# A change to a kernel

A Trainium2 kernel in Tile for eight cores. Each change is traced through the code before it is run; then its result is given, and at the end why.

## The inputs

From the reference program:

~~~python
kernel_name = 'mk_macaron_d1_jaxref_r8_2306fb'
~~~

The reference program's inputs, by name, type and shape, before any split over the cores:

~~~text
L0_attn_x: bfloat16 [1, 1024, 256]
L0_attn_w_qkv: bfloat16 [256, 768]
L0_attn_w_g: bfloat16 [256, 256]
L0_attn_w_proj: bfloat16 [256, 256]
L0_attn_gn_weight: bfloat16 [256]
L0_attn_gn_bias: bfloat16 [256]
L0_ffn_gate_w: bfloat16 [256, 768]
L0_ffn_up_w: bfloat16 [256, 768]
L0_ffn_down_w: bfloat16 [768, 256]
L0_ffn_gate_scale: bfloat16 [768]
L0_ffn_up_scale: bfloat16 [768]
L0_ffn_down_scale: bfloat16 [256]
~~~

## The kernel

This version passes the check below.

~~~python
import ml_dtypes
import numpy as np
import concourse.bass as bass
import concourse.tile as tile
from concourse import mybir
F32 = mybir.dt.float32
BF16 = mybir.dt.bfloat16
FP16 = mybir.dt.float16
I16 = mybir.dt.int16
ACTF = mybir.ActivationFunctionType
ALU = mybir.AluOpType
AX = mybir.AxisListType
EPS = 1e-5
GROUPS = [list(range(8))]
def input_shard_spec():
    return {"L0_attn_x": (None, ("core_a", "core_b", "hbm"), None)}
def _core_tables():
    C, H, D, T = 256, 16, 16, 1024
    d = np.arange(C)
    j = d // 2
    dim_scale = (2.0 * j + 0.4 * C) / (1.4 * C)
    inv_freq = 1.0 / 10000.0 ** (2.0 * j / C)
    pos = np.arange(T, dtype=np.float64)
    scale = dim_scale[:, None] ** (pos[None, :] / 512.0)
    ang = inv_freq[:, None] * pos[None, :]
    gamma = 1.0 - 2.0 ** (-5.0 - (d // D))
    dec = gamma[:, None] ** pos[None, :]
    sgn = np.where(d % 2 == 0, -1.0, 1.0)[:, None]
    cos, sin = np.cos(ang) * scale, np.sin(ang) * scale * sgn
    qf, kf = dec * D ** -0.5, 1.0 / dec
    tab = np.stack([np.stack([cos * qf, cos * kf]), np.stack([sin * qf, sin * kf])])
    tab = tab.reshape(2, 2, 2, 128, 8, 128).transpose(4, 3, 0, 1, 2, 5)
    tab = np.ascontiguousarray(tab.reshape(8 * 128, 1024)).astype(ml_dtypes.bfloat16)
    small = np.zeros((8, 128, 10), np.float32)
    for r in range(8):
        small[r, :, :r] = 1.0
    p = np.arange(128)
    small[:, :, 8] = ((p // 16) % 2 == 0)[None]
    small[:, :, 9] = ((p // 16) % 2 == 1)[None]
    return tab, small.reshape(8 * 128, 10)
def _consts():
    p = np.arange(128)
    ident = np.eye(128)
    causal = (p[:, None] <= p[None, :]).astype(np.float64)
    same = (p[:, None] // 16 == p[None, :] // 16).astype(np.float64)
    return np.concatenate([ident, causal, same / 16.0, same], axis=1).astype(ml_dtypes.bfloat16)
def kernel(tc, ins, outs):
    nc = tc.nc
    out = outs[0]
    x = ins["L0_attn_x"]
    pid = nc.sync.partition_id()
    tab_np, small_np = _core_tables()
    tab_d = nc.inline_tensor(tab_np, name="xpos_tab")
    small_d = nc.inline_tensor(small_np, name="core_small")
    const_d = nc.inline_tensor(_consts(), name="const_mats")
    with (
        tc.sbuf_pool(name="sb", bufs=1) as sb,
        tc.psum_pool(name="ps", bufs=8) as ps,
    ):
        def bank(shape, dt=F32, name="bank"):
            return ps.tile(shape, dt, tag="b", name=name)
        x_sb = sb.tile([128, 256], BF16, name="x_sb")
        nc.sync.dma_start(out=x_sb[:], in_=x[0])
        cst = sb.tile([128, 4, 128], BF16, name="cst")
        nc.scalar.dma_start(out=cst[:], in_=const_d[:, :].rearrange("p (a b) -> p a b", a=4))
        ident, causal, blk16, blk1 = (cst[:, i, :] for i in range(4))
        wg_r = sb.tile([128, 2, 768], BF16, name="wg_r")
        wu_r = sb.tile([128, 2, 768], BF16, name="wu_r")
        wd_r = sb.tile([128, 6, 256], BF16, name="wd_r")
        gview = ins["L0_ffn_gate_w"][:, :].rearrange("(k p) i -> p k i", p=128)
        uview = ins["L0_ffn_up_w"][:, :].rearrange("(k p) i -> p k i", p=128)
        for h in range(2):
            s = slice(h * 384, (h + 1) * 384)
            nc.sync.dma_start(out=wg_r[:, :, s], in_=gview[:, :, s])
            nc.sync.dma_start(out=wu_r[:, :, s], in_=uview[:, :, s])
        vec = sb.tile([16, 128], BF16, name="vec")
        for nm, a, n in (
            ("L0_ffn_gate_scale", 0, 6),
            ("L0_ffn_up_scale", 6, 6),
            ("L0_attn_gn_weight", 12, 2),
            ("L0_attn_gn_bias", 14, 2),
        ):
            nc.gpsimd.dma_start(out=vec[a:a + n, :], in_=ins[nm][:].rearrange("(a b) -> a b", b=128))
        nc.sync.dma_start(out=wd_r[:], in_=ins["L0_ffn_down_w"][:, :].rearrange("(k p) o -> p k o", p=128))
        ds_b = sb.tile([128, 256], BF16, name="ds_b")
        nc.gpsimd.dma_start(out=ds_b[:], in_=ins["L0_ffn_down_scale"][:].unsqueeze(0).broadcast_to([128, 256]))
        wqkv = sb.tile([128, 2, 768], BF16, name="wqkv")
        nc.sync.dma_start(out=wqkv[:], in_=ins["L0_attn_w_qkv"][:, :].rearrange("(k p) i -> p k i", p=128))
        wgt = sb.tile([128, 2, 256], BF16, name="wgt")
        nc.sync.dma_start(out=wgt[:], in_=ins["L0_attn_w_g"][:, :].rearrange("(k p) i -> p k i", p=128))
        wpr = sb.tile([128, 2, 256], BF16, name="wpr")
        nc.sync.dma_start(out=wpr[:], in_=ins["L0_attn_w_proj"][:, :].rearrange("(k p) i -> p k i", p=128))
        tab = sb.tile([128, 2, 4, 128], BF16, name="tab")
        nc.sync.dma_start(
            out=tab[:], in_=tab_d[bass.ds(pid * 128, 128), :].rearrange("p (c a t) -> p c a t", c=2, a=4)
        )
        small = sb.tile([128, 10], F32, name="small")
        nc.sync.dma_start(out=small[:], in_=small_d[bass.ds(pid * 128, 128), :])
        mhalf = sb.tile([128, 1], F32, name="mhalf")
        nc.gpsimd.memset(mhalf[:], -0.5)
        epst = sb.tile([128, 1], F32, name="epst")
        nc.gpsimd.memset(epst[:], EPS)
        v_eo = sb.tile([128, 2, 256], BF16, name="v_eo")
        nc.gpsimd.memset(v_eo[:], 0.0)
        identf = sb.tile([128, 128], F32, name="identf")
        nc.gpsimd.tensor_copy(identf[:], ident)
        def quant(dst, src, shape, nm):
            h = sb.tile(shape, FP16, name=nm)
            nc.vector.tensor_scalar(h[:], src, 2.0 ** -8 * (1 + 2.0 ** -13), None, ALU.mult)
            hi = h[:].bitcast(I16)
            big = 1.5 * 2.0 ** 30
            nc.vector.tensor_scalar(hi, hi, big, big, ALU.add, ALU.subtract)
            nc.vector.tensor_scalar(dst, h[:], 256.0, None, ALU.mult)
        wg_q = sb.tile([128, 2, 768], BF16, name="wg_q")
        wu_q = sb.tile([128, 2, 768], BF16, name="wu_q")
        wd_q = sb.tile([128, 6, 256], BF16, name="wd_q")
        for h in range(2):
            s = slice(h * 384, (h + 1) * 384)
            quant(wg_q[:, :, s], wg_r[:, :, s], [128, 2, 384], f"qg{h}")
            quant(wu_q[:, :, s], wu_r[:, :, s], [128, 2, 384], f"qu{h}")
        quant(wd_q[:], wd_r[:], [128, 6, 256], "qd")
        wds = sb.tile([128, 6, 256], BF16, name="wds")
        dsh = sb.tile([128, 256], BF16, name="dsh")
        nc.gpsimd.tensor_scalar(dsh[:], ds_b[:], 0.5, None, ALU.mult)
        nc.vector.tensor_mul(wds[:], wd_q[:], dsh[:].unsqueeze(1).broadcast_to([128, 6, 256]))
        vps = bank([128, 16], BF16, name="vps")
        nc.tensor.transpose(vps[:], vec[:], ident[:16, :16])
        vecs = sb.tile([128, 16], F32, name="vecs")
        nc.vector.tensor_copy(vecs[:], vps[:])
        wsw = sb.tile([128, 2, 512], BF16, name="wsw")
        for k in range(2):
            src = wqkv[:, k, 0:512].rearrange("p (a two) -> p a two", two=2)
            dst = wsw[:, k, :].rearrange("p (a two) -> p a two", two=2)
            for e in range(2):
                nc.gpsimd.tensor_copy(dst[:, :, e], src[:, :, 1 - e])
        wvc = sb.tile([128, 2, 256], BF16, name="wvc")
        wvs = sb.tile([128, 32], F32, name="wvs")
        wvview = wqkv[:, :, 512:768].rearrange("p k (h d) -> p k h d", d=16)
        nc.vector.tensor_reduce(wvs[:].rearrange("p (k h) -> p k h", k=2), wvview, op=ALU.add, axis=AX.X)
        wvm = sb.tile([128, 32], F32, name="wvm")
        nc.vector.tensor_scalar(wvm[:], wvs[:], 1.0 / 16, None, ALU.mult)
        for k in range(2):
            nc.vector.tensor_sub(
                wvc[:, k, :].rearrange("p (h d) -> p h d", d=16),
                wvview[:, k],
                wvm[:, 16 * k:16 * k + 16].unsqueeze(2).broadcast_to([128, 16, 16]),
            )
        def layernorm_T(src, nm):
            st = sb.tile([128, 6], F32, name=nm + "st")
            nc.vector.bn_stats(st[:], src)
            mv = sb.tile([128, 2], F32, name=nm + "mv")
            nc.vector.bn_aggr(mv[:], st[:])
            ve = sb.tile([128, 1], F32, name=nm + "ve")
            nc.vector.tensor_scalar(ve[:], mv[:, 1:2], EPS, None, ALU.add)
            rs = sb.tile([128, 1], F32, name=nm + "rs")
            nc.gpsimd.tensor_tensor(rs[:], ve[:], mhalf[:], op=ALU.pow)
            xc = sb.tile([128, 256], BF16, name=nm + "xc")
            nc.vector.tensor_scalar(xc[:], src, mv[:, 0:1], None, ALU.subtract)
            dg = sb.tile([128, 128], BF16, name=nm + "dg")
            nc.vector.tensor_scalar(dg[:], ident, rs[:], None, ALU.mult)
            tp = bank([128, 2, 128], name=nm + "tp")
            xT = sb.tile([128, 2, 128], BF16, name=nm + "xT")
            for m in range(2):
                nc.tensor.matmul(tp[:, m, :], lhsT=xc[:, m * 128:(m + 1) * 128], rhs=dg[:], start=True, stop=True)
            nc.vector.tensor_copy(xT[:], tp[:])
            return xT
        def ffn(xT, resid, resid_ident, nm):
            acc = bank([128, 256], name=nm + "acc")
            nc.tensor.matmul(acc[:], lhsT=resid_ident, rhs=resid, start=True, stop=False)
            fT = sb.tile([128, 6, 128], BF16, name=nm + "fT")
            sg = sb.tile([128, 6, 128], BF16, name=nm + "sg")
            for i in range(6):
                c = slice(i * 128, (i + 1) * 128)
                pg = bank([128, 128], name=nm + f"pg{i}")
                for k in range(2):
                    nc.tensor.matmul(pg[:], lhsT=wg_q[:, k, c], rhs=xT[:, k, :], start=k == 0, stop=k == 1)
                nc.scalar.activation(sg[:, i, :], pg[:], ACTF.Silu, scale=vecs[:, i:i + 1])
                pu = bank([128, 128], name=nm + f"pu{i}")
                for k in range(2):
                    nc.tensor.matmul(pu[:], lhsT=wu_q[:, k, c], rhs=xT[:, k, :], start=k == 0, stop=k == 1)
                nc.vector.scalar_tensor_tensor(
                    fT[:, i, :], pu[:], vecs[:, 6 + i:7 + i], sg[:, i, :], op0=ALU.mult, op1=ALU.mult
                )
            for i in range(6):
                nc.tensor.matmul(acc[:], lhsT=fT[:, i, :], rhs=wds[:, i, :], start=False, stop=i == 5)
            return acc
        xT1 = layernorm_T(x_sb[:], "l1")
        acc1 = ffn(xT1, x_sb[:], ident, "f1")
        x1 = sb.tile([128, 256], F32, name="x1")
        nc.scalar.copy(x1[:], acc1[:])
        xT2 = layernorm_T(acc1[:], "l2")
        pl = bank([128, 4, 128], name="pl")
        sw = bank([128, 4, 128], name="sw")
        for a in range(4):
            c = slice(a * 128, (a + 1) * 128)
            for k in range(2):
                nc.tensor.matmul(pl[:, a, :], lhsT=wqkv[:, k, c], rhs=xT2[:, k, :], start=k == 0, stop=k == 1)
        for a in range(4):
            c = slice(a * 128, (a + 1) * 128)
            for k in range(2):
                nc.tensor.matmul(sw[:, a, :], lhsT=wsw[:, k, c], rhs=xT2[:, k, :], start=k == 0, stop=k == 1)
        vp = bank([128, 256], name="vp")
        for k in range(2):
            nc.tensor.matmul(vp[:], lhsT=xT2[:, k, :], rhs=wvc[:, k, :], start=k == 0, stop=k == 1)
        gp = bank([128, 2, 128], name="gp")
        for a in range(2):
            for k in range(2):
                nc.tensor.matmul(
                    gp[:, a, :], lhsT=wgt[:, k, a * 128:(a + 1) * 128], rhs=xT2[:, k, :], start=k == 0, stop=k == 1
                )
        sgt = sb.tile([128, 2, 128], BF16, name="sgt")
        nc.scalar.activation(sgt[:], gp[:], ACTF.Silu)
        vpv = vp[:].rearrange("p (i e d) -> p i e d", e=2, d=16)
        for e in range(2):
            nc.scalar.copy(v_eo[:, e, :].rearrange("p (i e d) -> p i e d", e=2, d=16)[:, :, e, :], vpv[:, :, e, :])
        t1 = sb.tile([128, 4, 128], BF16, name="t1")
        t2 = sb.tile([128, 4, 128], BF16, name="t2")
        qk = sb.tile([128, 4, 128], BF16, name="qk")
        nc.vector.tensor_mul(t1[:], pl[:], tab[:, 0])
        nc.vector.tensor_mul(t2[:], sw[:], tab[:, 1])
        nc.vector.tensor_add(qk[:], t1[:], t2[:])
        ktp = bank([128, 2, 128], BF16, name="ktp")
        for m in range(2):
            nc.tensor.transpose(ktp[:, m, :], qk[:, 2 + m, :], ident)
        kr = sb.tile([128, 2, 128], BF16, name="kr")
        nc.vector.tensor_copy(kr[:], ktp[:])
        up = bank([128, 2, 128], name="up")
        for m in range(2):
            for e in range(2):
                nc.tensor.matmul(
                    up[:, m, :], lhsT=kr[:, m, :], rhs=v_eo[:, e, m * 128:(m + 1) * 128], start=e == 0, stop=e == 1
                )
        ub = sb.tile([128, 2, 128], BF16, name="ub")
        nc.vector.tensor_mul(ub[:], up[:], blk1.unsqueeze(1).broadcast_to([128, 2, 128]))
        allu = sb.tile([128, 8, 256], BF16, name="allu")
        with tc.collective(replica_groups=GROUPS, shared_outs=[allu[:]], sems=1) as cc:
            (recv,) = cc.sems
            inc = cc.remote_dma_broadcast_einops(
                allu[:], ub[:].rearrange("p m d -> p (m d)"), remote_sem=recv, repeat="R p f -> S p R f"
            )
            cc.wait_inc(recv, inc, acquire=[allu[:]])
        qeo = sb.tile([128, 2, 2, 128], BF16, name="qeo")
        for e in range(2):
            nc.vector.tensor_scalar(qeo[:, :, e, :], qk[:, 0:2, :], small[:, 8 + e:9 + e], None, ALU.mult)
        qc = sb.tile([128, 7, 2, 128], BF16, name="qc")
        for c in range(7):
            nc.vector.tensor_scalar(qc[:, c], qk[:, 0:2, :], small[:, c:c + 1], None, ALU.mult)
        scm = []
        for i in range(4):
            r = slice(32 * i, 32 * i + 32)
            sc = bank([128, 4, 128], name=f"sc{i}")
            for m in range(2):
                nc.tensor.matmul(
                    sc[:, 2 * m:2 * m + 2, :], lhsT=qk[r, 2 + m, :], rhs=qeo[r, m, :, :], start=True, stop=True
                )
            sm = sb.tile([128, 4, 128], BF16, name=f"scm{i}")
            nc.vector.tensor_mul(sm[:], sc[:], causal.unsqueeze(1).broadcast_to([128, 4, 128]))
            scm.append(sm)
        ys = [bank([128, 128], name=f"y{m}") for m in range(2)]
        for m in range(2):
            for i in range(4):
                for e in range(2):
                    nc.tensor.matmul(
                        ys[m][32 * i:32 * i + 32, :],
                        lhsT=v_eo[:, e, m * 128 + 32 * i:m * 128 + 32 * i + 32],
                        rhs=scm[i][:, 2 * m + e, :],
                        start=e == 0,
                        stop=False,
                    )
            for c in range(7):
                nc.tensor.matmul(
                    ys[m][:], lhsT=allu[:, c, m * 128:(m + 1) * 128], rhs=qc[:, c, m, :], start=False, stop=c == 6
                )
        ysq = sb.tile([128, 2, 128], BF16, name="ysq")
        for m in range(2):
            nc.scalar.activation(ysq[:, m, :], ys[m][:], ACTF.Square)
        var = bank([128, 2, 128], name="var")
        nc.tensor.matmul(var[:], lhsT=blk16, rhs=ysq[:], start=True, stop=True)
        lnv = sb.tile([128, 2, 128], F32, name="lnv")
        nc.scalar.activation(lnv[:], var[:], ACTF.Ln, bias=epst[:])
        rsg = sb.tile([128, 2, 128], BF16, name="rsg")
        nc.scalar.activation(rsg[:], lnv[:], ACTF.Exp, scale=-0.5)
        og = sb.tile([128, 2, 128], BF16, name="og")
        for m in range(2):
            a = sb.tile([128, 128], BF16, name=f"gn_a{m}")
            nc.vector.tensor_mul(a[:], ys[m][:], rsg[:, m, :])
            b = sb.tile([128, 128], BF16, name=f"gn_b{m}")
            nc.vector.tensor_scalar(b[:], a[:], vecs[:, 12 + m:13 + m], vecs[:, 14 + m:15 + m], ALU.mult, ALU.add)
            nc.vector.tensor_mul(og[:, m, :], b[:], sgt[:, m, :])
        acc2 = bank([128, 256], name="acc2")
        nc.tensor.matmul(acc2[:], lhsT=identf[:], rhs=x1[:], start=True, stop=False)
        for m in range(2):
            nc.tensor.matmul(acc2[:], lhsT=og[:, m, :], rhs=wpr[:, m, :], start=False, stop=m == 1)
        x2 = sb.tile([128, 256], F32, name="x2")
        nc.scalar.copy(x2[:], acc2[:])
        xT3 = layernorm_T(acc2[:], "l3")
        acc3 = ffn(xT3, x2[:], identf[:], "f2")
        fin = sb.tile([128, 256], BF16, name="fin")
        nc.vector.tensor_copy(fin[:], acc3[:])
        allx = sb.tile([128, 8, 256], BF16, name="allx")
        with tc.collective(replica_groups=GROUPS, shared_outs=[allx[:]], sems=1) as cc:
            (recv,) = cc.sems
            inc = cc.remote_dma_broadcast_einops(allx[:], fin[:], remote_sem=recv, repeat="R p f -> S p R f")
            cc.wait_inc(recv, inc, acquire=[allx[:]])
        nc.sync.dma_start(out=out[0].rearrange("(r p) f -> p r f", p=128), in_=allx[:])
~~~

## The check

Each version is built for the chip and then run in the instruction-level simulator with its race detector on. The run must end, and the outputs must be finite and agree with the reference within bounds. A version can fail by a data race, a semaphore race, a deadlock, NaN or inf, wrong values, a read of memory that it has not written, or a refusal by the build. The simulator fills memory that was never written with NaN and refuses most reads of bytes that still belong to an earlier tile. Tile gives a tile its slot at its first write; tiles of one tag take their slots in the order in which the code first writes them, while other ready work may be reordered; a deadlock over slots is found when the kernel is built.

## Change 1, to the kernel above

~~~diff
--- before.py
+++ after.py
@@ -43,7 +43,11 @@
     ident = np.eye(128)
     causal = (p[:, None] <= p[None, :]).astype(np.float64)
     same = (p[:, None] // 16 == p[None, :] // 16).astype(np.float64)
-    return np.concatenate([ident, causal, same / 16.0, same], axis=1).astype(ml_dtypes.bfloat16)
+    pair = (p[:, None] // 32 == p[None, :] // 32).astype(np.float64)
+    blk32 = ((p[:, None] % 32) // 16 == np.arange(32)[None, :] // 16).astype(np.float64)
+    return np.concatenate([ident, causal, same / 16.0, ident - same / 16.0, pair, blk32], axis=1).astype(
+        ml_dtypes.bfloat16
+    )
 def kernel(tc, ins, outs):
     nc = tc.nc
     out = outs[0]
@@ -61,9 +65,10 @@
             return ps.tile(shape, dt, tag="b", name=name)
         x_sb = sb.tile([128, 256], BF16, name="x_sb")
         nc.sync.dma_start(out=x_sb[:], in_=x[0])
-        cst = sb.tile([128, 4, 128], BF16, name="cst")
-        nc.scalar.dma_start(out=cst[:], in_=const_d[:, :].rearrange("p (a b) -> p a b", a=4))
-        ident, causal, blk16, blk1 = (cst[:, i, :] for i in range(4))
+        cst = sb.tile([128, 672], BF16, name="cst")
+        nc.scalar.dma_start(out=cst[:], in_=const_d[:, :])
+        ident, causal, blk16, cen, pair = (cst[:, 128 * i:128 * i + 128] for i in range(5))
+        blk32 = cst[:, 640:672]
         wg_r = sb.tile([128, 2, 768], BF16, name="wg_r")
         wu_r = sb.tile([128, 2, 768], BF16, name="wu_r")
         wd_r = sb.tile([128, 6, 256], BF16, name="wd_r")
@@ -73,100 +78,96 @@
             s = slice(h * 384, (h + 1) * 384)
             nc.sync.dma_start(out=wg_r[:, :, s], in_=gview[:, :, s])
             nc.sync.dma_start(out=wu_r[:, :, s], in_=uview[:, :, s])
-        vec = sb.tile([16, 128], BF16, name="vec")
-        for nm, a, n in (
-            ("L0_ffn_gate_scale", 0, 6),
-            ("L0_ffn_up_scale", 6, 6),
-            ("L0_attn_gn_weight", 12, 2),
-            ("L0_attn_gn_bias", 14, 2),
-        ):
-            nc.gpsimd.dma_start(out=vec[a:a + n, :], in_=ins[nm][:].rearrange("(a b) -> a b", b=128))
+        vec = sb.tile([12, 128], BF16, name="vec")
+        nc.scalar.dma_start(out=vec[0:6, :], in_=ins["L0_ffn_gate_scale"][:].rearrange("(a b) -> a b", b=128))
+        nc.scalar.dma_start(out=vec[6:12, :], in_=ins["L0_ffn_up_scale"][:].rearrange("(a b) -> a b", b=128))
         nc.sync.dma_start(out=wd_r[:], in_=ins["L0_ffn_down_w"][:, :].rearrange("(k p) o -> p k o", p=128))
         ds_b = sb.tile([128, 256], BF16, name="ds_b")
         nc.gpsimd.dma_start(out=ds_b[:], in_=ins["L0_ffn_down_scale"][:].unsqueeze(0).broadcast_to([128, 256]))
         wqkv = sb.tile([128, 2, 768], BF16, name="wqkv")
         nc.sync.dma_start(out=wqkv[:], in_=ins["L0_attn_w_qkv"][:, :].rearrange("(k p) i -> p k i", p=128))
-        wgt = sb.tile([128, 2, 256], BF16, name="wgt")
-        nc.sync.dma_start(out=wgt[:], in_=ins["L0_attn_w_g"][:, :].rearrange("(k p) i -> p k i", p=128))
-        wpr = sb.tile([128, 2, 256], BF16, name="wpr")
-        nc.sync.dma_start(out=wpr[:], in_=ins["L0_attn_w_proj"][:, :].rearrange("(k p) i -> p k i", p=128))
         tab = sb.tile([128, 2, 4, 128], BF16, name="tab")
         nc.sync.dma_start(
             out=tab[:], in_=tab_d[bass.ds(pid * 128, 128), :].rearrange("p (c a t) -> p c a t", c=2, a=4)
         )
         small = sb.tile([128, 10], F32, name="small")
         nc.sync.dma_start(out=small[:], in_=small_d[bass.ds(pid * 128, 128), :])
+        wgt = sb.tile([128, 2, 256], BF16, name="wgt")
+        nc.sync.dma_start(out=wgt[:], in_=ins["L0_attn_w_g"][:, :].rearrange("(k p) i -> p k i", p=128))
+        gnv = sb.tile([4, 128], BF16, name="gnv")
+        nc.gpsimd.dma_start(out=gnv[0:2, :], in_=ins["L0_attn_gn_weight"][:].rearrange("(a b) -> a b", b=128))
+        nc.gpsimd.dma_start(out=gnv[2:4, :], in_=ins["L0_attn_gn_bias"][:].rearrange("(a b) -> a b", b=128))
+        wpr = sb.tile([128, 2, 256], BF16, name="wpr")
+        nc.sync.dma_start(out=wpr[:], in_=ins["L0_attn_w_proj"][:, :].rearrange("(k p) i -> p k i", p=128))
         mhalf = sb.tile([128, 1], F32, name="mhalf")
         nc.gpsimd.memset(mhalf[:], -0.5)
         epst = sb.tile([128, 1], F32, name="epst")
         nc.gpsimd.memset(epst[:], EPS)
-        v_eo = sb.tile([128, 2, 256], BF16, name="v_eo")
-        nc.gpsimd.memset(v_eo[:], 0.0)
-        identf = sb.tile([128, 128], F32, name="identf")
-        nc.gpsimd.tensor_copy(identf[:], ident)
-        def quant(dst, src, shape, nm):
-            h = sb.tile(shape, FP16, name=nm)
-            nc.vector.tensor_scalar(h[:], src, 2.0 ** -8 * (1 + 2.0 ** -13), None, ALU.mult)
-            hi = h[:].bitcast(I16)
-            big = 1.5 * 2.0 ** 30
-            nc.vector.tensor_scalar(hi, hi, big, big, ALU.add, ALU.subtract)
-            nc.vector.tensor_scalar(dst, h[:], 256.0, None, ALU.mult)
-        wg_q = sb.tile([128, 2, 768], BF16, name="wg_q")
-        wu_q = sb.tile([128, 2, 768], BF16, name="wu_q")
-        wd_q = sb.tile([128, 6, 256], BF16, name="wd_q")
-        for h in range(2):
-            s = slice(h * 384, (h + 1) * 384)
-            quant(wg_q[:, :, s], wg_r[:, :, s], [128, 2, 384], f"qg{h}")
-            quant(wu_q[:, :, s], wu_r[:, :, s], [128, 2, 384], f"qu{h}")
-        quant(wd_q[:], wd_r[:], [128, 6, 256], "qd")
-        wds = sb.tile([128, 6, 256], BF16, name="wds")
-        dsh = sb.tile([128, 256], BF16, name="dsh")
-        nc.gpsimd.tensor_scalar(dsh[:], ds_b[:], 0.5, None, ALU.mult)
-        nc.vector.tensor_mul(wds[:], wd_q[:], dsh[:].unsqueeze(1).broadcast_to([128, 6, 256]))
-        vps = bank([128, 16], BF16, name="vps")
-        nc.tensor.transpose(vps[:], vec[:], ident[:16, :16])
-        vecs = sb.tile([128, 16], F32, name="vecs")
-        nc.vector.tensor_copy(vecs[:], vps[:])
-        wsw = sb.tile([128, 2, 512], BF16, name="wsw")
-        for k in range(2):
-            src = wqkv[:, k, 0:512].rearrange("p (a two) -> p a two", two=2)
-            dst = wsw[:, k, :].rearrange("p (a two) -> p a two", two=2)
-            for e in range(2):
-                nc.gpsimd.tensor_copy(dst[:, :, e], src[:, :, 1 - e])
-        wvc = sb.tile([128, 2, 256], BF16, name="wvc")
-        wvs = sb.tile([128, 32], F32, name="wvs")
-        wvview = wqkv[:, :, 512:768].rearrange("p k (h d) -> p k h d", d=16)
-        nc.vector.tensor_reduce(wvs[:].rearrange("p (k h) -> p k h", k=2), wvview, op=ALU.add, axis=AX.X)
-        wvm = sb.tile([128, 32], F32, name="wvm")
-        nc.vector.tensor_scalar(wvm[:], wvs[:], 1.0 / 16, None, ALU.mult)
-        for k in range(2):
-            nc.vector.tensor_sub(
-                wvc[:, k, :].rearrange("p (h d) -> p h d", d=16),
-                wvview[:, k],
-                wvm[:, 16 * k:16 * k + 16].unsqueeze(2).broadcast_to([128, 16, 16]),
-            )
-        def layernorm_T(src, nm):
+        ones = sb.tile([128, 128], BF16, name="ones")
+        nc.gpsimd.memset(ones[:], 1.0)
+        def stats(src, nm):
             st = sb.tile([128, 6], F32, name=nm + "st")
             nc.vector.bn_stats(st[:], src)
             mv = sb.tile([128, 2], F32, name=nm + "mv")
             nc.vector.bn_aggr(mv[:], st[:])
+            return mv
+        def center(src, mv, nm):
+            xc = sb.tile([128, 256], BF16, name=nm + "xc")
+            nc.vector.tensor_scalar(xc[:], src, mv[:, 0:1], None, ALU.subtract)
+            return xc
+        def rstd_pool(mv, nm):
             ve = sb.tile([128, 1], F32, name=nm + "ve")
             nc.vector.tensor_scalar(ve[:], mv[:, 1:2], EPS, None, ALU.add)
             rs = sb.tile([128, 1], F32, name=nm + "rs")
             nc.gpsimd.tensor_tensor(rs[:], ve[:], mhalf[:], op=ALU.pow)
-            xc = sb.tile([128, 256], BF16, name=nm + "xc")
-            nc.vector.tensor_scalar(xc[:], src, mv[:, 0:1], None, ALU.subtract)
-            dg = sb.tile([128, 128], BF16, name=nm + "dg")
-            nc.vector.tensor_scalar(dg[:], ident, rs[:], None, ALU.mult)
-            tp = bank([128, 2, 128], name=nm + "tp")
+            return ve, rs
+        def transposed(src, nm, eng):
+            tp = bank([128, 2, 128], BF16, name=nm + "tp")
             xT = sb.tile([128, 2, 128], BF16, name=nm + "xT")
             for m in range(2):
-                nc.tensor.matmul(tp[:, m, :], lhsT=xc[:, m * 128:(m + 1) * 128], rhs=dg[:], start=True, stop=True)
-            nc.vector.tensor_copy(xT[:], tp[:])
+                nc.tensor.transpose(tp[:, m, :], src[:, m * 128:(m + 1) * 128], ident)
+            if eng == "act":
+                nc.scalar.copy(xT[:], tp[:])
+            else:
+                nc.vector.tensor_copy(xT[:], tp[:])
             return xT
-        def ffn(xT, resid, resid_ident, nm):
-            acc = bank([128, 256], name=nm + "acc")
-            nc.tensor.matmul(acc[:], lhsT=resid_ident, rhs=resid, start=True, stop=False)
+        def scaled(xc, rs, nm):
+            xn = sb.tile([128, 256], BF16, name=nm + "xn")
+            nc.vector.tensor_scalar(xn[:], xc[:], rs[:], None, ALU.mult)
+            return xn
+        Q0 = 2.0 ** -8 * (1 + 2.0 ** -13)
+        BIG = 1.5 * 2.0 ** 30
+        def quant16(src, shape, nm, eng):
+            h = sb.tile(shape, FP16, name=nm)
+            if eng == "act":
+                nc.scalar.mul(h[:], src, Q0)
+            elif eng == "pool":
+                nc.gpsimd.tensor_scalar(h[:], src, Q0, 1.0, ALU.mult, ALU.mult)
+            else:
+                nc.vector.tensor_scalar(h[:], src, Q0, None, ALU.mult)
+            hi = h[:].bitcast(I16)
+            nc.vector.tensor_scalar(hi, hi, BIG, BIG, ALU.add, ALU.subtract)
+            return h
+        wg_q = sb.tile([128, 2, 768], BF16, name="wg_q")
+        wu_q = sb.tile([128, 2, 768], BF16, name="wu_q")
+        wds = sb.tile([128, 6, 256], BF16, name="wds")
+        def quant_gu(h):
+            s = slice(h * 384, (h + 1) * 384)
+            hg = quant16(wg_r[:, :, s], [128, 2, 384], f"qg{h}", "dve" if h == 0 else "act")
+            nc.vector.tensor_scalar(wg_q[:, :, s], hg[:], 256.0, None, ALU.mult)
+            hu = quant16(wu_r[:, :, s], [128, 2, 384], f"qu{h}", "dve" if h == 0 else "pool")
+            nc.vector.tensor_scalar(wu_q[:, :, s], hu[:], 256.0, None, ALU.mult)
+        mv1 = stats(x_sb[:], "l1")
+        ve1, rs1 = rstd_pool(mv1, "l1")
+        xc1 = center(x_sb[:], mv1, "l1")
+        quant_gu(0)
+        xT1 = transposed(scaled(xc1, rs1, "l1"), "l1", "act")
+        vps = bank([128, 12], BF16, name="vps")
+        nc.tensor.transpose(vps[:], vec[:], ident[:12, :12])
+        vecs = sb.tile([128, 12], F32, name="vecs")
+        nc.vector.tensor_copy(vecs[:], vps[:])
+        quant_gu(1)
+        def ffn_chunks(xT, nm):
             fT = sb.tile([128, 6, 128], BF16, name=nm + "fT")
             sg = sb.tile([128, 6, 128], BF16, name=nm + "sg")
             for i in range(6):
@@ -181,122 +182,199 @@
                 nc.vector.scalar_tensor_tensor(
                     fT[:, i, :], pu[:], vecs[:, 6 + i:7 + i], sg[:, i, :], op0=ALU.mult, op1=ALU.mult
                 )
-            for i in range(6):
-                nc.tensor.matmul(acc[:], lhsT=fT[:, i, :], rhs=wds[:, i, :], start=False, stop=i == 5)
-            return acc
-        xT1 = layernorm_T(x_sb[:], "l1")
-        acc1 = ffn(xT1, x_sb[:], ident, "f1")
+            return fT
+        acc1 = bank([128, 256], name="acc1")
+        nc.tensor.matmul(acc1[:], lhsT=ident, rhs=x_sb[:], start=True, stop=False)
+        fT1 = ffn_chunks(xT1, "f1")
+        dsh = sb.tile([128, 256], BF16, name="dsh")
+        nc.gpsimd.tensor_scalar(dsh[:], ds_b[:], 128.0, 1.0, ALU.mult, ALU.mult)
+        hd = quant16(wd_r[:], [128, 6, 256], "qd", "pool")
+        nc.vector.tensor_mul(wds[:], hd[:], dsh[:].unsqueeze(1).broadcast_to([128, 6, 256]))
+        for i in range(6):
+            nc.tensor.matmul(acc1[:], lhsT=fT1[:, i, :], rhs=wds[:, i, :], start=False, stop=i == 5)
+        identf = sb.tile([128, 128], F32, name="identf")
+        nc.gpsimd.tensor_copy(identf[:], ident)
+        v_eo = sb.tile([128, 2, 256], BF16, name="v_eo")
+        nc.gpsimd.memset(v_eo[:], 0.0)
+        wsw = sb.tile([128, 2, 512], BF16, name="wsw")
+        for k in range(2):
+            src = wqkv[:, k, 0:512].rearrange("p (a two) -> p a two", two=2)
+            dst = wsw[:, k, :].rearrange("p (a two) -> p a two", two=2)
+            for e in range(2):
+                nc.gpsimd.tensor_copy(dst[:, :, e], src[:, :, 1 - e])
+        mci = sb.tile([128, 7, 128], BF16, name="mci")
+        for c in range(7):
+            nc.gpsimd.tensor_scalar(mci[:, c, :], ident, small[:, c:c + 1], 1.0, ALU.mult, ALU.mult)
+        gps = bank([128, 4], BF16, name="gps")
+        nc.tensor.transpose(gps[:], gnv[:], ident[:4, :4])
+        gns = sb.tile([128, 4], F32, name="gns")
+        nc.scalar.copy(gns[:], gps[:])
+        mv2 = stats(acc1[:], "l2")
+        xc2 = center(acc1[:], mv2, "l2")
+        xT2 = transposed(xc2, "l2", "dve")
         x1 = sb.tile([128, 256], F32, name="x1")
         nc.scalar.copy(x1[:], acc1[:])
-        xT2 = layernorm_T(acc1[:], "l2")
-        pl = bank([128, 4, 128], name="pl")
-        sw = bank([128, 4, 128], name="sw")
-        for a in range(4):
-            c = slice(a * 128, (a + 1) * 128)
-            for k in range(2):
-                nc.tensor.matmul(pl[:, a, :], lhsT=wqkv[:, k, c], rhs=xT2[:, k, :], start=k == 0, stop=k == 1)
-        for a in range(4):
-            c = slice(a * 128, (a + 1) * 128)
-            for k in range(2):
-                nc.tensor.matmul(sw[:, a, :], lhsT=wsw[:, k, c], rhs=xT2[:, k, :], start=k == 0, stop=k == 1)
-        vp = bank([128, 256], name="vp")
-        for k in range(2):
-            nc.tensor.matmul(vp[:], lhsT=xT2[:, k, :], rhs=wvc[:, k, :], start=k == 0, stop=k == 1)
-        gp = bank([128, 2, 128], name="gp")
-        for a in range(2):
-            for k in range(2):
-                nc.tensor.matmul(
-                    gp[:, a, :], lhsT=wgt[:, k, a * 128:(a + 1) * 128], rhs=xT2[:, k, :], start=k == 0, stop=k == 1
-                )
-        sgt = sb.tile([128, 2, 128], BF16, name="sgt")
-        nc.scalar.activation(sgt[:], gp[:], ACTF.Silu)
-        vpv = vp[:].rearrange("p (i e d) -> p i e d", e=2, d=16)
+        ve2, rs2 = rstd_pool(mv2, "l2")
+        rsq2 = sb.tile([128, 1], F32, name="rsq2")
+        nc.vector.reciprocal(rsq2[:], ve2[:])
+        deps = sb.tile([128, 128], BF16, name="deps")
+        nc.vector.tensor_scalar(deps[:], ident, ve2[:], EPS, ALU.mult, ALU.mult)
+        def proj2(w, off, nm):
+            t = bank([128, 2, 128], name=nm)
+            for m in range(2):
+                c = slice(off + m * 128, off + (m + 1) * 128)
+                for k in range(2):
+                    nc.tensor.matmul(t[:, m, :], lhsT=w[:, k, c], rhs=xT2[:, k, :], start=k == 0, stop=k == 1)
+            return t
+        def rope(a, nm):
+            pl = proj2(wqkv, 256 * a, nm + "pl")
+            t1 = sb.tile([128, 2, 128], BF16, name=nm + "t1")
+            nc.vector.tensor_mul(t1[:], pl[:], tab[:, 0, 2 * a:2 * a + 2, :])
+            sw = proj2(wsw, 256 * a, nm + "sw")
+            t2 = sb.tile([128, 2, 128], BF16, name=nm + "t2")
+            nc.vector.tensor_mul(t2[:], sw[:], tab[:, 1, 2 * a:2 * a + 2, :])
+            r = sb.tile([128, 2, 128], BF16, name=nm + "r")
+            nc.vector.tensor_add(r[:], t1[:], t2[:])
+            return r
+        kT = rope(1, "k")
+        vtp = proj2(wqkv, 512, "vtp")
+        vT = sb.tile([128, 2, 128], BF16, name="vT")
+        nc.scalar.copy(vT[:], vtp[:])
+        vp = bank([128, 2, 128], name="vp")
+        for m in range(2):
+            nc.tensor.matmul(vp[:, m, :], lhsT=vT[:, m, :], rhs=cen, start=True, stop=True)
+        vpv = vp[:].rearrange("p m (i e d) -> p (m i) e d", e=2, d=16)
         for e in range(2):
-            nc.scalar.copy(v_eo[:, e, :].rearrange("p (i e d) -> p i e d", e=2, d=16)[:, :, e, :], vpv[:, :, e, :])
-        t1 = sb.tile([128, 4, 128], BF16, name="t1")
-        t2 = sb.tile([128, 4, 128], BF16, name="t2")
-        qk = sb.tile([128, 4, 128], BF16, name="qk")
-        nc.vector.tensor_mul(t1[:], pl[:], tab[:, 0])
-        nc.vector.tensor_mul(t2[:], sw[:], tab[:, 1])
-        nc.vector.tensor_add(qk[:], t1[:], t2[:])
+            nc.scalar.mul(
+                v_eo[:, e, :].rearrange("p (i e d) -> p i e d", e=2, d=16)[:, :, e, :], vpv[:, :, e, :], rsq2[:]
+            )
         ktp = bank([128, 2, 128], BF16, name="ktp")
         for m in range(2):
-            nc.tensor.transpose(ktp[:, m, :], qk[:, 2 + m, :], ident)
-        kr = sb.tile([128, 2, 128], BF16, name="kr")
-        nc.vector.tensor_copy(kr[:], ktp[:])
-        up = bank([128, 2, 128], name="up")
-        for m in range(2):
-            for e in range(2):
-                nc.tensor.matmul(
-                    up[:, m, :], lhsT=kr[:, m, :], rhs=v_eo[:, e, m * 128:(m + 1) * 128], start=e == 0, stop=e == 1
-                )
-        ub = sb.tile([128, 2, 128], BF16, name="ub")
-        nc.vector.tensor_mul(ub[:], up[:], blk1.unsqueeze(1).broadcast_to([128, 2, 128]))
-        allu = sb.tile([128, 8, 256], BF16, name="allu")
+            nc.tensor.transpose(ktp[:, m, :], kT[:, m, :], ident)
+        krow = sb.tile([128, 2, 128], BF16, name="krow")
+        nc.vector.tensor_copy(krow[:], ktp[:])
+        up = bank([128, 2, 32], name="up")
+        for i in range(4):
+            for m in range(2):
+                for e in range(2):
+                    o = m * 128 + 32 * i
+                    nc.tensor.matmul(
+                        up[32 * i:32 * i + 32, m, :],
+                        lhsT=krow[:, m, 32 * i:32 * i + 32],
+                        rhs=v_eo[:, e, o:o + 32],
+                        start=e == 0,
+                        stop=e == 1,
+                    )
+        ub = sb.tile([128, 64], BF16, name="ub")
+        nc.vector.tensor_mul(
+            ub[:].rearrange("p (m d) -> p m d", m=2), up[:], blk32.unsqueeze(1).broadcast_to([128, 2, 32])
+        )
+        allu = sb.tile([128, 8, 64], BF16, name="allu")
         with tc.collective(replica_groups=GROUPS, shared_outs=[allu[:]], sems=1) as cc:
             (recv,) = cc.sems
-            inc = cc.remote_dma_broadcast_einops(
-                allu[:], ub[:].rearrange("p m d -> p (m d)"), remote_sem=recv, repeat="R p f -> S p R f"
-            )
+            inc = cc.remote_dma_broadcast_einops(allu[:], ub[:], remote_sem=recv, repeat="R p f -> S p R f")
             cc.wait_inc(recv, inc, acquire=[allu[:]])
+        qT = rope(0, "q")
         qeo = sb.tile([128, 2, 2, 128], BF16, name="qeo")
         for e in range(2):
-            nc.vector.tensor_scalar(qeo[:, :, e, :], qk[:, 0:2, :], small[:, 8 + e:9 + e], None, ALU.mult)
-        qc = sb.tile([128, 7, 2, 128], BF16, name="qc")
-        for c in range(7):
-            nc.vector.tensor_scalar(qc[:, c], qk[:, 0:2, :], small[:, c:c + 1], None, ALU.mult)
+            nc.vector.tensor_scalar(qeo[:, :, e, :], qT[:], small[:, 8 + e:9 + e], None, ALU.mult)
+        gp = bank([128, 256], name="gp")
+        for k in range(2):
+            nc.tensor.matmul(gp[:], lhsT=xT2[:, k, :], rhs=wgt[:, k, :], start=k == 0, stop=k == 1)
+        sgr = sb.tile([128, 256], BF16, name="sgr")
+        silu_g = nc.scalar.activation(sgr[:], gp[:], ACTF.Silu, scale=rs2[:])
+        with tc.issue_after(silu_g.ins):
+            pre = nc.scalar.preload_act_table_set("natural_log_exp_and_others")
         scm = []
         for i in range(4):
             r = slice(32 * i, 32 * i + 32)
             sc = bank([128, 4, 128], name=f"sc{i}")
             for m in range(2):
                 nc.tensor.matmul(
-                    sc[:, 2 * m:2 * m + 2, :], lhsT=qk[r, 2 + m, :], rhs=qeo[r, m, :, :], start=True, stop=True
+                    sc[:, 2 * m:2 * m + 2, :], lhsT=kT[r, m, :], rhs=qeo[r, m, :, :], start=True, stop=True
                 )
             sm = sb.tile([128, 4, 128], BF16, name=f"scm{i}")
-            nc.vector.tensor_mul(sm[:], sc[:], causal.unsqueeze(1).broadcast_to([128, 4, 128]))
+            cb = causal.unsqueeze(1).broadcast_to([128, 4, 128])
+            if i < 2:
+                nc.vector.tensor_mul(sm[:], sc[:], cb)
+            else:
+                raw = sb.tile([128, 4, 128], BF16, name=f"scr{i}")
+                nc.scalar.copy(raw[:], sc[:])
+                if i == 2:
+                    nc.gpsimd.affine_select(
+                        out=sm[:], in_=raw[:], pattern=[[0, 4], [1, 128]], compare_op=ALU.is_ge, fill=0.0,
+                        base=0, channel_multiplier=-1,
+                    )
+                else:
+                    nc.vector.tensor_mul(sm[:], raw[:], cb)
             scm.append(sm)
-        ys = [bank([128, 128], name=f"y{m}") for m in range(2)]
-        for m in range(2):
-            for i in range(4):
+        y = bank([128, 2, 128], name="y")
+        for i in range(4):
+            for m in range(2):
                 for e in range(2):
                     nc.tensor.matmul(
-                        ys[m][32 * i:32 * i + 32, :],
+                        y[32 * i:32 * i + 32, m, :],
                         lhsT=v_eo[:, e, m * 128 + 32 * i:m * 128 + 32 * i + 32],
                         rhs=scm[i][:, 2 * m + e, :],
-                        start=e == 0,
+                        start=m == 0 and e == 0,
                         stop=False,
                     )
-            for c in range(7):
-                nc.tensor.matmul(
-                    ys[m][:], lhsT=allu[:, c, m * 128:(m + 1) * 128], rhs=qc[:, c, m, :], start=False, stop=c == 6
-                )
+        sgp = bank([128, 2, 128], BF16, name="sgp")
+        for m in range(2):
+            nc.tensor.transpose(sgp[:, m, :], sgr[:, m * 128:(m + 1) * 128], ident)
+        sgw = sb.tile([128, 2, 128], BF16, name="sgw")
+        sgb = sb.tile([128, 2, 128], BF16, name="sgb")
+        for m in range(2):
+            nc.scalar.mul(sgw[:, m, :], sgp[:, m, :], gns[:, m:m + 1])
+            nc.scalar.mul(sgb[:, m, :], sgp[:, m, :], gns[:, 2 + m:3 + m])
+        acc2 = bank([128, 256], name="acc2")
+        nc.tensor.matmul(acc2[:], lhsT=identf[:], rhs=x1[:], start=True, stop=False)
+        for m in range(2):
+            nc.tensor.matmul(acc2[:], lhsT=sgb[:, m, :], rhs=wpr[:, m, :], start=False, stop=False)
+        var = bank([128, 2, 128], name="var")
+        nc.tensor.matmul(
+            var[:], lhsT=ones[:], rhs=deps[:].unsqueeze(1).broadcast_to([128, 2, 128]), start=True, stop=False
+        )
+        pp = bank([128, 2, 32], name="pp")
+        for c in range(7):
+            nc.tensor.matmul(pp[:], lhsT=mci[:, c, :], rhs=allu[:, c, :], start=c == 0, stop=c == 6)
+        pb = sb.tile([128, 2, 128], BF16, name="pb")
+        nc.vector.tensor_mul(
+            pb[:].rearrange("p m (j d) -> p m j d", j=4),
+            pp[:].unsqueeze(2).broadcast_to([128, 2, 4, 32]),
+            pair.rearrange("p (j d) -> p j d", j=4).unsqueeze(1).broadcast_to([128, 2, 4, 32]),
+        )
+        for m in range(2):
+            nc.tensor.matmul(y[:, m, :], lhsT=pb[:, m, :], rhs=qT[:, m, :], start=False, stop=m == 1)
         ysq = sb.tile([128, 2, 128], BF16, name="ysq")
-        for m in range(2):
-            nc.scalar.activation(ysq[:, m, :], ys[m][:], ACTF.Square)
-        var = bank([128, 2, 128], name="var")
-        nc.tensor.matmul(var[:], lhsT=blk16, rhs=ysq[:], start=True, stop=True)
+        nc.scalar.activation(ysq[:], y[:], ACTF.Square)
+        nc.tensor.matmul(var[:], lhsT=blk16, rhs=ysq[:], start=False, stop=True)
+        ysw = sb.tile([128, 2, 128], BF16, name="ysw")
+        nc.vector.tensor_mul(ysw[:], y[:], sgw[:])
         lnv = sb.tile([128, 2, 128], F32, name="lnv")
-        nc.scalar.activation(lnv[:], var[:], ACTF.Ln, bias=epst[:])
+        with tc.issue_after(pre.ins):
+            nc.scalar.activation(lnv[:], var[:], ACTF.Ln)
         rsg = sb.tile([128, 2, 128], BF16, name="rsg")
         nc.scalar.activation(rsg[:], lnv[:], ACTF.Exp, scale=-0.5)
         og = sb.tile([128, 2, 128], BF16, name="og")
-        for m in range(2):
-            a = sb.tile([128, 128], BF16, name=f"gn_a{m}")
-            nc.vector.tensor_mul(a[:], ys[m][:], rsg[:, m, :])
-            b = sb.tile([128, 128], BF16, name=f"gn_b{m}")
-            nc.vector.tensor_scalar(b[:], a[:], vecs[:, 12 + m:13 + m], vecs[:, 14 + m:15 + m], ALU.mult, ALU.add)
-            nc.vector.tensor_mul(og[:, m, :], b[:], sgt[:, m, :])
-        acc2 = bank([128, 256], name="acc2")
-        nc.tensor.matmul(acc2[:], lhsT=identf[:], rhs=x1[:], start=True, stop=False)
+        nc.vector.tensor_mul(og[:], ysw[:], rsg[:])
         for m in range(2):
             nc.tensor.matmul(acc2[:], lhsT=og[:, m, :], rhs=wpr[:, m, :], start=False, stop=m == 1)
+        mv3 = stats(acc2[:], "l3")
+        ln3 = sb.tile([128, 1], F32, name="ln3")
+        nc.scalar.activation(ln3[:], mv3[:, 1:2], ACTF.Ln, bias=epst[:])
+        rs3 = sb.tile([128, 1], F32, name="rs3")
+        nc.scalar.activation(rs3[:], ln3[:], ACTF.Exp, scale=-0.5)
+        xc3 = center(acc2[:], mv3, "l3")
+        xT3 = transposed(scaled(xc3, rs3, "l3"), "l3", "dve")
         x2 = sb.tile([128, 256], F32, name="x2")
         nc.scalar.copy(x2[:], acc2[:])
-        xT3 = layernorm_T(acc2[:], "l3")
-        acc3 = ffn(xT3, x2[:], identf[:], "f2")
+        fT2 = ffn_chunks(xT3, "f2")
+        acc3 = bank([128, 256], name="acc3")
+        for i in range(6):
+            nc.tensor.matmul(acc3[:], lhsT=fT2[:, i, :], rhs=wds[:, i, :], start=i == 0, stop=i == 5)
         fin = sb.tile([128, 256], BF16, name="fin")
-        nc.vector.tensor_copy(fin[:], acc3[:])
+        nc.vector.tensor_add(fin[:], acc3[:], x2[:])
         allx = sb.tile([128, 8, 256], BF16, name="allx")
         with tc.collective(replica_groups=GROUPS, shared_outs=[allx[:]], sems=1) as cc:
             (recv,) = cc.sems
~~~

### Trace

1. Hunks in order.
 - `_consts`: width 512 becomes 672, with `cen`, `pair` and `blk32` added and `blk1` gone.
 - `cst` is 2-D. `vec` has 12 rows, and a new `gnv` has 4.
 - Loads are reordered and `ones` is added.
 - `layernorm_T` is split into `stats`, `center`, `rstd_pool`, `scaled` and `transposed`, the last with BF16 PSUM transposes.
 - `quant16` spreads over ACT, Pool and DVE. `wds` comes straight from `hd` and `dsh`.
 - Attention uses an unnormalised `xT2`. V is centred through `cen`, and `v_eo` is scaled by `rsq2`.
 - `up` and `ub` shrink to 32-wide blocks, and `allu` to [128, 8, 64].
 - `pp`, `pb` and `mci` replace `qc`. `y` is one bank.
 - The gate is computed in rows and transposed. The GN bias goes into `acc2`, and epsilon enters `var` by matmul.
 - A table preload with two `issue_after` blocks is added. The final residual is a DVE add.

2. Constants. Five 128-wide matrices give 640, plus 32 gives 672. `range(5)` yields ident, causal, blk16, cen, pair, and `cst[:, 640:672]` is blk32. The values 15/16 and -1/16 are exact in bf16. Agrees.

3. Scale vectors. `vec[0:6]` and `vec[6:12]` fill all 12 rows. The transpose with `ident[:12, :12]` gives [128, 12], an even count of 2-byte elements. `ffn_chunks` reads columns i and 6+i, at most 11. `gnv` rows 0:2 and 2:4 are both written; `gns` columns m and 2+m are read. All bytes have a writer.

4. Quantisation. `hi` still rounds to multiples of 128 (the fp32 step near 1.5·2^30). Does dropping the separate multiply by 256 change `wds`? Before: 256·h·0.5·ds = 128·h·ds. Now: `hd` times `dsh` = 128·ds. Equal up to a skipped rounding. The Pool forms touch SBUF only. `wds` is written by `tensor_mul` before the first matmul that reads it.

5. First layernorm. `scaled(xc1, rs1)` is row-normalised, then transposed into a BF16 tile matching its input; each half is 128 elements starting on a 4-byte boundary. The Trainium skill's PSUM page says such a transpose places each element at its own address and clears the bank's bits. Nothing accumulates in `tp`, so the clearing is harmless.

6. Is the missing rstd in the second layernorm restored everywhere? With ve = variance + EPS and r = ve^-1/2, q, k and v each lack one r.
 - `v_eo` is multiplied by 1/ve = r² on token partitions, covering k's and v's factor for source token s.
 - q lacks r for query token t, so y = y_true/r_t and its head variance is var_true·ve_t.
 - The needed term is EPS·ve_t. `deps` is diag(ve·EPS), and `ones` as lhsT gives out[c, m, t] = sum over p of deps[p, t] = EPS·ve_t. The same `var` bank then adds blk16·ysq.
 - Hence y/sqrt(var + EPS·ve) equals the reference. The gate uses `scale=rs2[:]` on [token, 256] rows, where the token is the partition. Every use is covered.

7. V. `vT` is [channel, token]; `lhsT=vT[:, m, :], rhs=cen` gives [token, channel] with head means removed. Is `(m i)` mergeable? i has 4 steps of 32, total 128, which is m's step. The views are [128, 8, 16] on both sides. The zero half of `v_eo` comes from the Pool memset written earlier in code.

8. Rope. `proj2(wqkv, 256*a)`: a=1 reads columns 256..511 (k) and table rows 2:4; a=0 reads 0..255 and 0:2. The table order is cos/sin, then q/k, then half. `wsw` has 512 columns, maximum used 511. Agrees.

9. State. For i=0, m=0: out partitions 0..31, lhsT channels 0..31, rhs `v_eo` columns 0..31. For i=3, m=1: partitions 96..127, columns 224..255. In one quadrant, m=1's start clears bits after m=0 has finished both e; data remain and nothing more is added to m=0. `blk32` keeps same-head entries. Each `ub` row has 64 values, matching `allu`'s f=64.

10. Prefix sum. `mci[:, c, :]` is ident times the 0/1 mask; `pp` sums c=0..6 in its own bank. Out is [128, 2, 32] while rhs is [128, 64]: 64 elements each, but a differing rank, which no matmul in the passing code had. The instruction streams 64 columns either way; the Trainium skill does not say whether a builder compares ranks. This stays a small refusal risk. `pb[p, m, 32j+d]` = pp[p, m, d] where p//32 = j, which is the block-diagonal state. It has one PSUM input, one SBUF input and three free dims. Legal.

11. The `y` bank. For quadrant i the order is (m0,e0) start, (m0,e1), (m1,e0), (m1,e1).
 - Is m1's first write without start safe? The Trainium skill's PSUM page says start clears the whole bank on that quadrant, and a later write overwrites where the bit is clear. m=0 set only columns 0..127, so columns 128..255 overwrite on (m1,e0) and accumulate on (m1,e1).
 - Starts for i=1..3 touch other quadrants only. By i=3 every bit of columns 0..255 is set, so the `pb` matmuls add.
 - Could (m1,e0) be issued before (m0,e0)? Both need the same `scm[i]` and `v_eo`, so they become ready together, and code order decides; two TensorE writes in one bank keep queue order.
 - `y[:, 0, :]` never gets a stop of its own; the PSUM page says that flag has no observable effect on hardware. Contraction is over 128 rows with differing column tiles, so no row-tile clash arises.

12. Score masks. `affine_select` evaluates t - p >= 0, the same set as p <= t, with 0.0 elsewhere, on SBUF `raw`. Score row tiles 32i each have their own bank. The ACT and DVE paths read distinct tiles.

13. Slots. Eight banks rotate. Around the end of attention the live set is `y`, `sgp`, `acc2`, `var`, `pp`: five. During scores it is at most `gp`, sc0..sc3 and `y`. `acc1` plus pg/pu pairs also fits. At a blocked write some bank's release depends only on readers of earlier work, none of them behind the blocked write. No cycle.

14. ACT tables. Preload follows the Silu, Ln follows the preload; between them are Copy-type operations and Square. The edges all run forward. Ln and Exp share `natural_log_exp_and_others`, as the ScalarE page states. `ln3` reads variance with bias `epst`, written by the memset. Ln inputs are positive.

15. Output algebra. `acc2` = x1 + (sg·b)·W + (y·rsg·w·sg)·W, the former formula distributed. It has one start, by the identf matmul, and later groups in other banks do not clear it. `acc3` starts at i=0 and x2 is added in fp32 on DVE. Receive buffers `allu` and `allx` have no earlier local writer.

16. Weighing. No certain fault was found. The riskiest access is the startless write to `y[32i:32i+32, 1, :]`, closed by `start=m == 0 and e == 0` clearing the whole bank quadrant first. Residual risks are a builder check on the `pp` matmul's rank, and extra bf16 rounding. The forecast is a pass.

Verdict before the run: it passes the check (chance of passing: 80 in 100).

### Result

The version passed the check.

## Why change 1 passed

A near version deadlocked:

~~~text
concourse.bass_interp.DeadlockException: Deadlock detected!
Tile kr_315 (needed by I-316, InstTensorCopy from kernel.py::255) is waiting for a slot of tag 'kr' (without tag= or offset=, a tile's tag is its name) of pool 'sb' (bufs=1); all of that tag's slots are held by kr_298.
If the tiles on a line above must be live at the same time, raise bufs= for their tag or give some of them another tag.
Core 0, ins I-318, InstMatmult from kernel.py::261 deadlocked waiting for instruction I-316, InstTensorCopy from kernel.py::255 to complete in instruction I-318
[cut]
~~~

From that version to this one:

~~~diff
--- before.py
+++ after.py
@@ -252,6 +252,6 @@
         for m in range(2):
             nc.tensor.transpose(ktp[:, m, :], kT[:, m, :], ident)
-        kr = sb.tile([128, 2, 128], BF16, name="kr")
-        nc.vector.tensor_copy(kr[:], ktp[:])
+        krow = sb.tile([128, 2, 128], BF16, name="krow")
+        nc.vector.tensor_copy(krow[:], ktp[:])
         up = bank([128, 2, 32], name="up")
         for i in range(4):
@@ -261,5 +261,5 @@
                     nc.tensor.matmul(
                         up[32 * i:32 * i + 32, m, :],
-                        lhsT=kr[:, m, 32 * i:32 * i + 32],
+                        lhsT=krow[:, m, 32 * i:32 * i + 32],
                         rhs=v_eo[:, e, o:o + 32],
                         start=e == 0,
~~~

The likeliest break was a tile-name collision in pool `sb`. `rope(1, "k")` allocates its result with `name=nm + "r"`, so `kT` is a tile named `kr`. The change then needs another tile for the transposed keys.

The message states the rule: without `tag=` or `offset=`, a tile's tag is its name, and `bufs=1` gives that tag one slot. In the near version, `kr = sb.tile([128, 2, 128], BF16, name="kr")` shared the tag with `kT`. Its first write, `nc.vector.tensor_copy(kr[:], ktp[:])`, is I-316. It waits for the slot held by kr_298, which is `kT`.

`kT` is still needed by the later score matmuls, `lhsT=kT[r, m, :]`. Their banks, like all banks, have tag `b`, whose tiles are first written in code order, so they come behind `up`, and I-318, waiting for I-316, is one of the `up` matmuls. The copy needs the scores done, and the scores sit behind matmuls that need the copy. The message names the slot and the waiting matmul; the link through the scores is read from the code.

`name="krow"` gives the second tile its own tag and slot. In the kernel before the change, `kr` was safe because the keys lived in `qk` and no helper built that name.

The trace in hindsight. The forecast was right, but no step decided the real risk: the trace never expanded the names that `rope` builds or compared the `sb` tags. Step 13's "No cycle" rests only on PSUM banks under tag `b`. The statement holds for this version, but its grounds omit the `bufs=1` pool. 

Step 11's account of the `y` bank stands: one start per quadrant, then the m=1 write onto cleared bits. Step 10 left builder acceptance of the `pp` matmul's [128, 2, 32] output against a [128, 64] operand open; the pass settles that. It also settles the rounding doubt of step 16 for the check's inputs. A chip run is not run.

To carry over. When a change adds a helper that builds tile names from a prefix in a `bufs=1` pool, expand every generated name and compare it with the literal ones. Where two match, check whether the first tile still has readers held behind work that needs the second.
